# A change to a kernel

A Trainium2 kernel in Tile for eight cores. Each change is traced through the code before it is run; then its result is given, and at the end why.

## The inputs

From the reference program:

~~~python
kernel_name = 'mk_rec_standalone_d1_rec_r8_9c35a6'
_drawn_inputs = setup_float32
def setup_float32(seed: int=0):
    np.random.seed(seed)
    _w = jnp.asarray
    def _rec_inputs():
        import jax
        import jax.numpy as jnp
        _rk = jax.random.key(0)
        r_goods = -6.35064e-05 + 0.99983 * jax.random.normal(jax.random.fold_in(_rk, 1), (2048, 200, 32), jnp.float32)
        r_candidate_ad = -0.00499425 + 1.0058 * jax.random.normal(jax.random.fold_in(_rk, 2), (2048, 32), jnp.float32)
        return (r_goods, r_candidate_ad)
    r_goods, r_candidate_ad = _rec_inputs()
    def _L0_rec_setup():
        import jax, jax.numpy as jnp
        import numpy as np
        B, N, K = (1024, 200, 32)
        HID = 36
        IN_DIM = K * (K + 2)
        key = jax.random.key(0)
        ks = jax.random.split(key, 4)
        candidate_ad = jax.random.normal(ks[0], (B, K), dtype=jnp.float32)
        goods = jax.random.normal(ks[1], (B, N, K), dtype=jnp.float32)
        W1 = jax.random.normal(ks[2], (IN_DIM, HID), dtype=jnp.float32) * (1.0 / np.sqrt(IN_DIM))
        b1 = jnp.zeros((HID,), dtype=jnp.float32)
        W2 = jax.random.normal(ks[3], (HID, 1), dtype=jnp.float32) * (1.0 / np.sqrt(HID))
        b2 = jnp.zeros((1,), dtype=jnp.float32)
        return {'candidate_ad': candidate_ad, 'goods': goods, 'W1': W1, 'b1': b1, 'W2': W2, 'b2': b2}
    _L0_rec_all = _L0_rec_setup()
    _L0_rec_in = {k: v for k, v in _L0_rec_all.items() if k in ('W1', 'b1', 'W2', 'b2')}
    del _L0_rec_all
    return {'r_goods': r_goods, 'r_candidate_ad': r_candidate_ad, 'L0_rec_W1': _L0_rec_in['W1'], 'L0_rec_b1': _L0_rec_in['b1'], 'L0_rec_W2': _L0_rec_in['W2'], 'L0_rec_b2': _L0_rec_in['b2']}
def setup_float32(seed=0):
    import zlib
    import numpy as np
    out = dict(_drawn_inputs(seed))
    spreads = {'L0_rec_b1': (0.0, 0.352)}
    factors = {}
    for name, (base, spread) in spreads.items():
        noise = np.random.default_rng([zlib.crc32(name.encode()), seed]).standard_normal(out[name].shape)
        drawn = base * np.exp(spread * noise) if base else spread * noise
        out[name] = jnp.asarray(drawn.astype(out[name].dtype))
    for name, factor in factors.items():
        out[name] = (out[name] * factor).astype(out[name].dtype)
    return out
def setup_inputs():
    return {k: jnp.asarray(v).astype(jnp.bfloat16) for k, v in setup_float32(0).items()}
~~~

## The kernel

This version passes the check below.

~~~python
from concourse import mybir
import concourse.bass as bass
BF = mybir.dt.bfloat16
F32 = mybir.dt.float32
ACTF = mybir.ActivationFunctionType
ALU = mybir.AluOpType
ONES2 = 1.0019378662109375
def input_shard_spec():
    a = ("core_a", "core_b", "hbm")
    return {"r_goods": (a, None, None), "r_candidate_ad": (a, None)}
NT = 22
NG = 8
NA = 4
DG = 2
BATCHES = [(0, 5), (5, 10), (10, 15), (15, 19), (19, 21), (21, 22)]
def kernel(tc, ins, outs):
    nc = tc.nc
    goods = ins["r_goods"]
    ad = ins["r_candidate_ad"]
    W1, b1, W2, b2 = (ins["L0_rec_" + s] for s in ("W1", "b1", "W2", "b2"))
    out = outs[0]
    def dram(ap, off, dims):
        return bass.AP(tensor=ap.tensor, offset=ap.offset + off, ap=dims)
    gf = goods[:, :, :]
    with tc.sbuf_pool(name="sb", bufs=1) as sb, \
            tc.psum_pool(name="ps", bufs=1) as ps, tc.psum_pool(name="pp", bufs=3) as pp:
        L = sb.tile([96, NT, 800], BF, name="L")
        L25 = sb.tile([100, 66, 256], BF, name="L25")
        G = [sb.tile([128, 800], BF, name=f"G{i}") for i in range(NG)]
        BD = sb.tile([128, 88, 128], BF, name="BD")
        Dsb = sb.tile([96, 88, 36], BF, name="Dsb")
        Waug = sb.tile([33, 1152], BF, name="Waug")
        Whj = sb.tile([128, 36, 32], BF, name="Whj")
        Wk = sb.tile([33, 36], BF, name="Wk")
        adl = sb.tile([32, 256], BF, name="adl")
        adT = sb.tile([128, 264], BF, name="adT")
        bsb = sb.tile([22, 4, 128], BF, name="bsb")
        w2c = sb.tile([108, 1], BF, name="w2c")
        W2BD = sb.tile([108, 3], BF, name="W2BD")
        b2b = sb.tile([100, 1], BF, name="b2b")
        b2f = sb.tile([100, 1], F32, name="b2f")
        A = [sb.tile([108, 828], BF, name=f"A{i}") for i in range(NA)]
        mask1 = sb.tile([100, 4], BF, name="mask1")
        SI = sb.tile([128, 4, 32], BF, name="SI")
        w_sb = sb.tile([100, 66, 8], BF, name="w_sb")
        Wm = sb.tile([100, 66, 8, 4], BF, name="Wm")
        Y = sb.tile([128, 4, 264], BF, name="Y")
        R = sb.tile([128, 64], BF, name="R")
        every = sb.tile([128, 8, 64], BF, name="every")
        Z = sb.tile([128, 512], BF, name="Z")
        dum = sb.tile([1, 1], F32, name="dum")
        wps = ps.tile([128, 512], F32, name="wps")
        ops = ps.tile([128, 512], F32, name="ops")
        def load_L(t0, t1):
            if t0 == 0:
                nc.sync.dma_start(out=L[64:96, 0, :], in_=dram(gf, 0, [[800, 32], [1, 800]]))
            else:
                nc.sync.dma_start(out=L[:, t0:t1, :], in_=dram(gf, (12 * t0 - 8) * 6400, [[800, 96], [76800, t1 - t0], [1, 800]]))
        def load_L25(t0, t1):
            c0, c1 = max(3 * t0, 2), 3 * t1
            nc.sync.dma_start(out=L25[:, c0:c1, :], in_=dram(gf, (4 * c0 - 8) * 6400, [[256, 100], [25600, c1 - c0], [1, 256]]))
        w1f = W1[:, :]
        with tc.manual_schedule():
            nc.scalar.dma_start(out=Waug[0:32, :], in_=dram(w1f, 64 * 36, [[1152, 32], [1, 1152]]))
            nc.sync.dma_start(out=adl[:].rearrange("p (a i) -> p a i", a=8), in_=ad.rearrange("(a p) i -> p a i", p=32))
            nc.sync.dma_start(out=Waug[32:33, :], in_=dram(w1f, 32 * 36, [[1152, 1], [1, 1152]]))
            nc.scalar.dma_start(out=Wk[0:32, :], in_=W1[0:32, :])
            nc.sync.dma_start(out=Wk[32:33, :], in_=b1.rearrange("(o h) -> o h", o=1))
            load_L(0, 1)
            load_L(1, 3)
            load_L(3, 6)
            nc.vector.memset(Z[:].bitcast(F32), 0.0)
            nc.gpsimd.memset(dum[:], 0.0)
            nc.gpsimd.memset(adT[32:64, :].bitcast(F32), 0.0)
            nc.gpsimd.memset(adT[64:128, :].bitcast(F32), 0.0)
            nc.gpsimd.memset(adT[0:32, 0:8], 0.0)
            nc.gpsimd.memset(adT[32:33, :].bitcast(F32), ONES2)
            nc.vector.memset(Whj[32:64].bitcast(F32), 0.0)
            nc.vector.memset(Whj[64:128].bitcast(F32), 0.0)
            nc.scalar.activation(dum[:], dum[:], ACTF.Sigmoid)
            nc.gpsimd.memset(BD[:, 0:16, :].bitcast(F32), 0.0)
            nc.gpsimd.memset(G[0][0:64, :].bitcast(F32), 0.0)
            for i in range(NA):
                nc.gpsimd.memset(A[i][:, 800:828], 0.0)
            nc.gpsimd.memset(BD[:, 16:, :].bitcast(F32), 0.0)
            for i in range(4, NG):
                nc.gpsimd.memset(G[i][96:128, :].bitcast(F32), ONES2)
            def dummies(n, w):
                for _ in range(n):
                    nc.tensor.matmul(ops[:, 0:w], Z[:, 0:128], Z[:, 0:w], start=True, stop=True)
            dummies(5, 512)
            nc.vector.transpose(adT[0:32, 8:264], adl[:])
            nc.vector.memset(bsb[:], 0.0)
            wj = Waug[:].rearrange("p (j h) -> p h j", h=36)
            nc.vector.tensor_copy(Whj[0:33, 0:20, :], wj[:, 0:20, :])
            nc.scalar.activation(Whj[0:33, 20:36, :], wj[:, 20:36, :], ACTF.Identity)
            adk = adT[0:33].rearrange("p (t c) -> p c t", c=12)
            for k in range(4):
                for q in range(3):
                    c = 36 * (3 * k + q)
                    nc.tensor.matmul(wps[0:22, c:c + 36], adk[:, 4 * q + k, :], Wk[:], start=True, stop=True)
            nc.vector.tensor_copy(bsb[:, :, 0:108], wps[0:22, 0:432].rearrange("p (k c) -> p k c", k=4))
            for i in range(4):
                nc.vector.memset(G[i][96:128, :].bitcast(F32), ONES2)
            def bias_dma(t0, t1):
                nc.sync.dma_start(out=BD[96:97, 4 * t0:4 * t1, :].rearrange("p (t k) c -> p t k c", k=4), in_=bsb[t0:t1])
            load_L(6, 8)
            bias_dma(0, 4)
            load_L(8, 10)
            bias_dma(4, NT)
            adq = adT[:].rearrange("p (t q k) -> p q t k", q=3, k=4)
            Dv = Dsb[:].rearrange("p g h -> p h g")
            def newP():
                return pp.tile([128, 4, 256], F32, name="P")
            for h0 in range(0, 36, 10):
                m = min(10, 36 - h0)
                P = newP()
                Pf = P[:].rearrange("p (a b) c -> p a (b c)", a=2)
                for a in range(2):
                    mm = min(5, m - 5 * a)
                    if mm <= 0:
                        continue
                    hb = h0 + 5 * a
                    for i in range(mm):
                        for q in range(3):
                            nc.tensor.matmul(Pf[32 * q:32 * q + 32, a, i * 88:i * 88 + 88], Whj[:, hb + i, :], adq[:, q], start=True, stop=True)
                    i_ = Pf[0:96, a, 0:88 * mm].rearrange("p (h g) -> p h g", g=88)
                    if hb in (10, 25):
                        nc.vector.tensor_copy(Dv[:, hb:hb + mm, :], i_)
                    else:
                        nc.scalar.activation(Dv[:, hb:hb + mm, :], i_, ACTF.Identity)
            dummies(6, 256)
            def diag(t0, t1, engs):
                for q in range(3):
                    o = BD[32 * q:32 * q + 32, 4 * t0:4 * t1, 36 * q:36 * q + 36].bitcast(F32)
                    i = Dsb[32 * q:32 * q + 32, 4 * t0:4 * t1, :].bitcast(F32)
                    if engs[q] is nc.scalar:
                        nc.scalar.activation(o, i, ACTF.Copy)
                    else:
                        engs[q].tensor_copy(o, i)
            def tr(T):
                g = G[T % NG]
                if T == 0:
                    nc.vector.transpose(g[64:96, :], L[64:96, 0, :])
                else:
                    nc.vector.transpose(g[0:96, :], L[:, T, :])
            def mm1(T):
                P = newP()
                g = G[T % NG][:].rearrange("p (nn k ng) -> p k ng nn", k=4, ng=8)
                for k in range(4):
                    nc.tensor.matmul(P[:, k, 0:200], BD[:, 4 * T + k, :], g[:, k], start=True, stop=True)
                a = A[T % NA]
                nc.scalar.activation(a[:, 0:800].rearrange("p (nn k n) -> p k nn n", nn=8, k=4),
                                     P[0:108, :, 0:200].rearrange("p k (n nn) -> p k nn n", nn=8), ACTF.Sigmoid)
            def mm2(T, bi):
                t0, _ = BATCHES[bi]
                a = A[T % NA]
                base = (bi % 2) * 256 + (T - t0) * 24
                wv = wps[:, base:base + 24].rearrange("p (q nn) -> p nn q", nn=8)
                for nn in range(8):
                    nc.tensor.matmul(wv[:, nn, :], a[:, nn * 100:nn * 100 + 128], W2BD[:], start=True, stop=True)
            def evac_w(bi, last=False):
                t0, t1 = BATCHES[bi]
                n = 24 * (t1 - t0)
                c0, c1 = 3 * t0, 3 * t1
                base = (bi % 2) * 256
                m = 8 * (c1 - c0)
                wo = Wm[:, c0:c1].rearrange("p c n k -> p (c n) k")
                mk = mask1[:].unsqueeze(1).to_broadcast([100, m, 4])
                if last:
                    nc.vector.scalar_tensor_tensor(out=wo, in0=wps[0:100, base:base + n].unsqueeze(2).to_broadcast([100, m, 4]),
                                                   scalar=b2f[:, 0:1], in1=mk, op0=ALU.add, op1=ALU.mult)
                    return
                nc.scalar.activation(w_sb[:, c0:c1, :], wps[0:100, base:base + n].rearrange("p (c n) -> p c n", n=8), ACTF.Identity, bias=b2f[:, 0:1])
                nc.gpsimd.tensor_tensor(out=wo, in0=w_sb[:, c0:c1, :].rearrange("p c n -> p (c n)").unsqueeze(2).to_broadcast([100, m, 4]),
                                        in1=mk, op=ALU.mult)
            def mm3(bi):
                t0, t1 = BATCHES[bi]
                c0, c1 = 3 * t0, 3 * t1
                base = (bi % 2) * 256
                for c in range(max(c0, 2), c1):
                    o = ops[:, base + 16 * (c - c0):base + 16 * (c - c0) + 16]
                    for hf in range(2):
                        nc.tensor.matmul(o, L25[:, c, 128 * hf:128 * hf + 128],
                                         Wm[:, c, 4 * hf:4 * hf + 4, :].rearrange("p n k -> p (n k)"), start=(hf == 0), stop=(hf == 1))
            def evac_y(bi):
                t0, t1 = BATCHES[bi]
                c0, c1 = 3 * t0, 3 * t1
                base = (bi % 2) * 256
                a0 = max(c0, 2)
                nc.vector.tensor_copy(Y[:, :, 4 * a0:4 * c1].rearrange("p n (c k) -> p c n k", k=4),
                                      ops[:, base + 16 * (a0 - c0):base + 16 * (c1 - c0)].rearrange("p (c n k) -> p c n k", n=4, k=4))
            tr(0)
            tr(1)
            diag(0, DG, [nc.scalar, nc.vector, nc.vector])
            tr(2)
            tr(3)
            diag(DG, 6, [nc.gpsimd] * 3)
            diag(6, 12, [nc.gpsimd] * 3)
            diag(12, NT, [nc.gpsimd] * 3)
            nc.sync.dma_start(out=w2c[:], in_=dram(W2[:, :], 0, [[0, 3], [1, 36], [1, 1]]))
            nc.sync.dma_start(out=b2b[:], in_=dram(b2[:], 0, [[0, 100], [1, 1]]))
            nc.gpsimd.affine_select(out=W2BD[:], in_=w2c[:].to_broadcast([108, 3]), pattern=[[-36, 3]], compare_op=ALU.is_ge, fill=0.0, base=0, channel_multiplier=1)
            nc.gpsimd.affine_select(out=W2BD[:], in_=W2BD[:], pattern=[[36, 3]], compare_op=ALU.is_ge, fill=0.0, base=35, channel_multiplier=-1)
            nc.gpsimd.memset(mask1[:], 1.0)
            nc.gpsimd.affine_select(out=mask1[:], in_=mask1[:], pattern=[[-25, 4]], compare_op=ALU.is_ge, fill=0.0, base=0, channel_multiplier=1)
            nc.gpsimd.affine_select(out=mask1[:], in_=mask1[:], pattern=[[25, 4]], compare_op=ALU.is_ge, fill=0.0, base=24, channel_multiplier=-1)
            nc.gpsimd.tensor_copy(b2f[:], b2b[:])
            nc.gpsimd.memset(SI[:], 0.0)
            nc.gpsimd.affine_select(out=SI[:], in_=SI[:], pattern=[[-32, 4], [-1, 32]], compare_op=ALU.not_equal, fill=1.0, base=0, channel_multiplier=1)
            load_L(10, 14)
            load_L25(0, 5)
            load_L(14, 18)
            load_L25(5, 10)
            load_L(18, 22)
            for b in BATCHES[2:]:
                load_L25(*b)
            batch_of = {t: i for i, b in enumerate(BATCHES) for t in range(*b)}
            end_of = {b[1] - 1: i for i, b in enumerate(BATCHES)}
            pend = []
            ypend = []
            nb = len(BATCHES)
            for s in range(NT + 2):
                if 4 <= s + 4 < NT:
                    tr(s + 4)
                if s < NT:
                    mm1(s)
                T = s - 2
                if pend and pend[0][0] == s:
                    bi = pend.pop(0)[1]
                    mm3(bi)
                    ypend.append((s + 4, bi))
                if ypend and ypend[0][0] == s:
                    evac_y(ypend.pop(0)[1])
                if T >= 0:
                    mm2(T, batch_of[T])
                    if T in end_of:
                        bi = end_of[T]
                        if bi >= nb - 2:
                            for _, y in ypend:
                                evac_y(y)
                            ypend = []
                            for _, y in pend:
                                mm3(y)
                                evac_y(y)
                            pend = []
                        evac_w(bi, last=bi >= nb - 2)
                        if bi >= nb - 2:
                            mm3(bi)
                            evac_y(bi)
                        else:
                            pend.append((s + 3, bi))
            Yv = Y[:, :, 8:264].rearrange("p n (b t) -> p n t b", t=2)
            for hf in range(2):
                for n in range(4):
                    nc.tensor.matmul(wps[:, 256 + 32 * hf:256 + 32 * hf + 32], Yv[:, n, hf, :], SI[:, n, :], start=(n == 0), stop=(n == 3))
            nc.vector.tensor_copy(R[:], wps[:, 256:320])
        with tc.collective(replica_groups=[list(range(8))], shared_outs=[every[:]], sems=1) as cc:
            (recv,) = cc.sems
            cc.remote_dma_broadcast_einops(every[:], R[:], remote_sem=recv, repeat="R p f -> S p R f")
            cc.wait_inc(recv, 16, acquire=[every[:]])
        nc.sync.dma_start(out=out[:, :].flatten().rearrange("(r p f) -> p r f", r=8, p=128), in_=every[:])
~~~

## The check

Each version is built for the chip and then run in the instruction-level simulator with its race detector on. The run must end, and the outputs must be finite and agree with the reference within bounds. A version can fail by a data race, a semaphore race, a deadlock, NaN or inf, wrong values, a read of memory that it has not written, or a refusal by the build. The simulator fills memory that was never written with NaN and refuses most reads of bytes that still belong to an earlier tile. Tile gives a tile its slot at its first write; tiles of one tag take their slots in the order in which the code first writes them, while other ready work may be reordered; a deadlock over slots is found when the kernel is built.

## Change 1, to the kernel above

~~~diff
--- before.py
+++ after.py
@@ -1,3 +1,4 @@
+from contextlib import ExitStack
 from concourse import mybir
 import concourse.bass as bass
 BF = mybir.dt.bfloat16
@@ -23,7 +24,7 @@
         return bass.AP(tensor=ap.tensor, offset=ap.offset + off, ap=dims)
     gf = goods[:, :, :]
     with tc.sbuf_pool(name="sb", bufs=1) as sb, \
-            tc.psum_pool(name="ps", bufs=1) as ps, tc.psum_pool(name="pp", bufs=3) as pp:
+            tc.psum_pool(name="ps", bufs=1) as ps:
         L = sb.tile([96, NT, 800], BF, name="L")
         L25 = sb.tile([100, 66, 256], BF, name="L25")
         G = [sb.tile([128, 800], BF, name=f"G{i}") for i in range(NG)]
@@ -49,8 +50,8 @@
         every = sb.tile([128, 8, 64], BF, name="every")
         Z = sb.tile([128, 512], BF, name="Z")
         dum = sb.tile([1, 1], F32, name="dum")
-        wps = ps.tile([128, 512], F32, name="wps")
-        ops = ps.tile([128, 512], F32, name="ops")
+        wp = [ps.tile([128, 5, 3, 8], F32, name=f"wp{i}") for i in range(2)]
+        op = [ps.tile([128, 256], F32, name=f"op{i}") for i in range(2)]
         def load_L(t0, t1):
             if t0 == 0:
                 nc.sync.dma_start(out=L[64:96, 0, :], in_=dram(gf, 0, [[800, 32], [1, 800]]))
@@ -60,7 +61,7 @@
             c0, c1 = max(3 * t0, 2), 3 * t1
             nc.sync.dma_start(out=L25[:, c0:c1, :], in_=dram(gf, (4 * c0 - 8) * 6400, [[256, 100], [25600, c1 - c0], [1, 256]]))
         w1f = W1[:, :]
-        with tc.manual_schedule():
+        with ExitStack() as es, tc.manual_schedule():
             nc.scalar.dma_start(out=Waug[0:32, :], in_=dram(w1f, 64 * 36, [[1152, 32], [1, 1152]]))
             nc.sync.dma_start(out=adl[:].rearrange("p (a i) -> p a i", a=8), in_=ad.rearrange("(a p) i -> p a i", p=32))
             nc.sync.dma_start(out=Waug[32:33, :], in_=dram(w1f, 32 * 36, [[1152, 1], [1, 1152]]))
@@ -87,49 +88,50 @@
                 nc.gpsimd.memset(G[i][96:128, :].bitcast(F32), ONES2)
             def dummies(n, w):
                 for _ in range(n):
-                    nc.tensor.matmul(ops[:, 0:w], Z[:, 0:128], Z[:, 0:w], start=True, stop=True)
-            dummies(5, 512)
+                    nc.tensor.matmul(op[0][:, 0:w], Z[:, 0:128], Z[:, 0:w], start=True, stop=True)
+            dummies(10, 256)
+            def gones(i, eng):
+                eng.memset(G[i][96:128, :].bitcast(F32), ONES2)
+            gones(0, nc.vector)
             nc.vector.transpose(adT[0:32, 8:264], adl[:])
             nc.vector.memset(bsb[:], 0.0)
             wj = Waug[:].rearrange("p (j h) -> p h j", h=36)
             nc.vector.tensor_copy(Whj[0:33, 0:20, :], wj[:, 0:20, :])
+            gones(1, nc.vector)
+            gones(2, nc.vector)
             nc.scalar.activation(Whj[0:33, 20:36, :], wj[:, 20:36, :], ACTF.Identity)
             adk = adT[0:33].rearrange("p (t c) -> p c t", c=12)
-            for k in range(4):
-                for q in range(3):
-                    c = 36 * (3 * k + q)
-                    nc.tensor.matmul(wps[0:22, c:c + 36], adk[:, 4 * q + k, :], Wk[:], start=True, stop=True)
-            nc.vector.tensor_copy(bsb[:, :, 0:108], wps[0:22, 0:432].rearrange("p (k c) -> p k c", k=4))
-            for i in range(4):
-                nc.vector.memset(G[i][96:128, :].bitcast(F32), ONES2)
+            adq = adT[:].rearrange("p (t q k) -> p q t k", q=3, k=4)
+            Dv = Dsb[:].rearrange("p g h -> p h g")
             def bias_dma(t0, t1):
                 nc.sync.dma_start(out=BD[96:97, 4 * t0:4 * t1, :].rearrange("p (t k) c -> p t k c", k=4), in_=bsb[t0:t1])
-            load_L(6, 8)
-            bias_dma(0, 4)
-            load_L(8, 10)
-            bias_dma(4, NT)
-            adq = adT[:].rearrange("p (t q k) -> p q t k", q=3, k=4)
-            Dv = Dsb[:].rearrange("p g h -> p h g")
+            with tc.psum_pool(name="dp", bufs=4) as dp:
+                P = dp.tile([128, 512], F32, name="D")
+                for k in range(4):
+                    for q in range(3):
+                        c = 36 * (3 * k + q)
+                        nc.tensor.matmul(P[0:22, c:c + 36], adk[:, 4 * q + k, :], Wk[:], start=True, stop=True)
+                nc.vector.tensor_copy(bsb[:, :, 0:108], P[0:22, 0:432].rearrange("p (k c) -> p k c", k=4))
+                gones(3, nc.vector)
+                load_L(6, 8)
+                bias_dma(0, 4)
+                load_L(8, 10)
+                bias_dma(4, NT)
+                for hb in range(0, 36, 5):
+                    m = min(5, 36 - hb)
+                    P = dp.tile([128, 512], F32, name="D")
+                    for i in range(m):
+                        for q in range(3):
+                            nc.tensor.matmul(P[32 * q:32 * q + 32, i * 88:i * 88 + 88], Whj[:, hb + i, :], adq[:, q], start=True, stop=True)
+                    i_ = P[0:96, 0:88 * m].rearrange("p (h g) -> p h g", g=88)
+                    if hb in (5, 15, 25):
+                        nc.vector.tensor_copy(Dv[:, hb:hb + m, :], i_)
+                    else:
+                        nc.scalar.activation(Dv[:, hb:hb + m, :], i_, ACTF.Identity)
+                dummies(8, 256)
+            pp = es.enter_context(tc.psum_pool(name="pp", bufs=2))
             def newP():
                 return pp.tile([128, 4, 256], F32, name="P")
-            for h0 in range(0, 36, 10):
-                m = min(10, 36 - h0)
-                P = newP()
-                Pf = P[:].rearrange("p (a b) c -> p a (b c)", a=2)
-                for a in range(2):
-                    mm = min(5, m - 5 * a)
-                    if mm <= 0:
-                        continue
-                    hb = h0 + 5 * a
-                    for i in range(mm):
-                        for q in range(3):
-                            nc.tensor.matmul(Pf[32 * q:32 * q + 32, a, i * 88:i * 88 + 88], Whj[:, hb + i, :], adq[:, q], start=True, stop=True)
-                    i_ = Pf[0:96, a, 0:88 * mm].rearrange("p (h g) -> p h g", g=88)
-                    if hb in (10, 25):
-                        nc.vector.tensor_copy(Dv[:, hb:hb + mm, :], i_)
-                    else:
-                        nc.scalar.activation(Dv[:, hb:hb + mm, :], i_, ACTF.Identity)
-            dummies(6, 256)
             def diag(t0, t1, engs):
                 for q in range(3):
                     o = BD[32 * q:32 * q + 32, 4 * t0:4 * t1, 36 * q:36 * q + 36].bitcast(F32)
@@ -155,41 +157,37 @@
             def mm2(T, bi):
                 t0, _ = BATCHES[bi]
                 a = A[T % NA]
-                base = (bi % 2) * 256 + (T - t0) * 24
-                wv = wps[:, base:base + 24].rearrange("p (q nn) -> p nn q", nn=8)
+                wv = wp[bi % 2][:, T - t0]
                 for nn in range(8):
-                    nc.tensor.matmul(wv[:, nn, :], a[:, nn * 100:nn * 100 + 128], W2BD[:], start=True, stop=True)
+                    nc.tensor.matmul(wv[:, :, nn], a[:, nn * 100:nn * 100 + 128], W2BD[:], start=True, stop=True)
             def evac_w(bi, last=False):
                 t0, t1 = BATCHES[bi]
-                n = 24 * (t1 - t0)
                 c0, c1 = 3 * t0, 3 * t1
-                base = (bi % 2) * 256
+                wv = wp[bi % 2][0:100, 0:t1 - t0].rearrange("p t q n -> p (t q n)")
                 m = 8 * (c1 - c0)
                 wo = Wm[:, c0:c1].rearrange("p c n k -> p (c n) k")
                 mk = mask1[:].unsqueeze(1).to_broadcast([100, m, 4])
                 if last:
-                    nc.vector.scalar_tensor_tensor(out=wo, in0=wps[0:100, base:base + n].unsqueeze(2).to_broadcast([100, m, 4]),
+                    nc.vector.scalar_tensor_tensor(out=wo, in0=wv.unsqueeze(2).to_broadcast([100, m, 4]),
                                                    scalar=b2f[:, 0:1], in1=mk, op0=ALU.add, op1=ALU.mult)
                     return
-                nc.scalar.activation(w_sb[:, c0:c1, :], wps[0:100, base:base + n].rearrange("p (c n) -> p c n", n=8), ACTF.Identity, bias=b2f[:, 0:1])
+                nc.scalar.activation(w_sb[:, c0:c1, :], wv.rearrange("p (c n) -> p c n", n=8), ACTF.Identity, bias=b2f[:, 0:1])
                 nc.gpsimd.tensor_tensor(out=wo, in0=w_sb[:, c0:c1, :].rearrange("p c n -> p (c n)").unsqueeze(2).to_broadcast([100, m, 4]),
                                         in1=mk, op=ALU.mult)
             def mm3(bi):
                 t0, t1 = BATCHES[bi]
                 c0, c1 = 3 * t0, 3 * t1
-                base = (bi % 2) * 256
                 for c in range(max(c0, 2), c1):
-                    o = ops[:, base + 16 * (c - c0):base + 16 * (c - c0) + 16]
+                    o = op[bi % 2][:, 16 * (c - c0):16 * (c - c0) + 16]
                     for hf in range(2):
                         nc.tensor.matmul(o, L25[:, c, 128 * hf:128 * hf + 128],
                                          Wm[:, c, 4 * hf:4 * hf + 4, :].rearrange("p n k -> p (n k)"), start=(hf == 0), stop=(hf == 1))
             def evac_y(bi):
                 t0, t1 = BATCHES[bi]
                 c0, c1 = 3 * t0, 3 * t1
-                base = (bi % 2) * 256
                 a0 = max(c0, 2)
                 nc.vector.tensor_copy(Y[:, :, 4 * a0:4 * c1].rearrange("p n (c k) -> p c n k", k=4),
-                                      ops[:, base + 16 * (a0 - c0):base + 16 * (c1 - c0)].rearrange("p (c n k) -> p c n k", n=4, k=4))
+                                      op[bi % 2][:, 16 * (a0 - c0):16 * (c1 - c0)].rearrange("p (c n k) -> p c n k", n=4, k=4))
             tr(0)
             tr(1)
             diag(0, DG, [nc.scalar, nc.vector, nc.vector])
@@ -251,10 +249,11 @@
                         else:
                             pend.append((s + 3, bi))
             Yv = Y[:, :, 8:264].rearrange("p n (b t) -> p n t b", t=2)
+            Rp = newP()[:, 0, 0:64]
             for hf in range(2):
                 for n in range(4):
-                    nc.tensor.matmul(wps[:, 256 + 32 * hf:256 + 32 * hf + 32], Yv[:, n, hf, :], SI[:, n, :], start=(n == 0), stop=(n == 3))
-            nc.vector.tensor_copy(R[:], wps[:, 256:320])
+                    nc.tensor.matmul(Rp[:, 32 * hf:32 * hf + 32], Yv[:, n, hf, :], SI[:, n, :], start=(n == 0), stop=(n == 3))
+            nc.vector.tensor_copy(R[:], Rp)
         with tc.collective(replica_groups=[list(range(8))], shared_outs=[every[:]], sems=1) as cc:
             (recv,) = cc.sems
             cc.remote_dma_broadcast_einops(every[:], R[:], remote_sem=recv, repeat="R p f -> S p R f")
~~~

### Trace

1. The diff, in order.
 - `ExitStack` is imported; pool `pp` (3 slots of 4 KiB) leaves the outer `with`.
 - `wps` and `ops` become `wp[0..1]` of [128, 5, 3, 8] and `op[0..1]` of [128, 256], F32, in `ps`.
 - `with ExitStack() as es, tc.manual_schedule()` opens the body.
 - Dummies go to `op[0]`, 10 at width 256; `gones` moves the ones memsets of G0 to G3.
 - The bias product and the 36 D matmul groups move into pool `dp`, tag D, 4 slots of [128, 512]; readers are spread over vector and scalar.
 - `pp` opens after `dp` closes, with bufs=2.
 - `mm2`, `evac_w`, `mm3` and `evac_y` index `wp[bi % 2]` and `op[bi % 2]`.
 - The final sum goes into `newP()[:, 0, 0:64]`.

2. PSUM space. There are 8 banks of 2 KiB per partition. A `wp` tile has 5·3·8·4 = 480 bytes and an `op` tile 1024 bytes; each is padded to a bank, so `ps` takes 4 under four distinct names. `dp` takes 4·2048 bytes = 4 banks, for 8 in total. After `dp` closes, `pp` takes 2·4096 bytes = 4 banks, again 8. If both pools were open together, 12 banks would be needed. The `with ... as dp` block ends before `es.enter_context(tc.psum_pool(name="pp", bufs=2))`, so they are not. The sum fits exactly.

3. Does bank reuse from `dp` to `pp` leave an unordered access? The first P is written in `mm1(0)`. In the `hb` loop the D readers are `tensor_copy` on vector for hb = 5, 15, 25 and `activation` on scalar for the others. Tile generates releases that depend on all accessors, so the new pool's first writes wait for them. Those readers all precede `mm1(0)` in code and depend only on D matmuls, which precede it on the tensor queue. No cycle forms. Every P reader takes `P[0:108, :, 0:200]`, which `mm1` has written on 128 partitions for all four k, so no old D byte is read.

4. The D tiles by hand. Tile 0 is the bias product: columns 36·(3k+q), last 396 to 432, inside 512; the copy reads 0:432 on partitions 0:22, all written. Tiles 1 to 8 are hb = 0, 5, ..., 35. For hb = 0, m = 5, columns 0:440 are written on partitions 0:96 by the three q slices, and 0:440 is read. For hb = 15, an earlier tile's slot returns; the bias copy comes earlier on vector. For hb = 35, m = 1, columns 0:88 are written and read. h values 0 to 35 are covered once, so every `Dsb` element has a writer. Each matmul has `start=True` and nothing accumulates, so cleared written-bits are harmless.

5. Are the ones rows still written before use? `gones(0)`, `gones(1)`, `gones(2)` and `gones(3)` all run on vector before `tr(0)`. They cover [96:128] of G0 to G3; G4 to G7 keep their gpsimd memsets. The transposes touch 0:96 or 64:96, and `G[0][0:64]` remains zeroed on gpsimd. All four survive the move.

6. The dummies write `op[0][:, 0:256]` from `Z[:, 0:256]`, 256 F32 columns, exactly the tile. Z is 512 wide and zeroed earlier. The later eight are tensor-only and end in queue order before `mm3(0)`, whose first matmul per column group has start set.

7. `mm2` layout. `wv = wp[bi % 2][:, T - t0]` is [128, 3, 8] and `wv[:, :, nn]` is [128, 3] with step 8. The old view `p (q nn) -> p nn q` wrote the same order, q outer. The operands are [108, 128] and [108, 3], giving 128 by 3. At nn = 7 the stationary slice is 700:828, with 800:828 zeroed on gpsimd. T - t0 is at most 4 (T = 4, 9, 14), inside dimension 5.

8. `evac_w` flattens `wp[...][0:100, 0:t1 - t0]` to 24·(t1-t0) columns. For batch 0 this is 120; for batch 5 it is 24, and m = 8·(66-63) = 24. All entries read were written by `mm2` in that batch. The `last` form has one PSUM tensor and one SBUF tensor starting at partition 0, so vector's limit of one PSUM tensor input, which the Trainium skill states on its PSUM page, holds.

9. `mm3` and `evac_y`. With c - c0 at most 14, columns end at 240, below 256. Batch 0 starts at c = 2, column 32, and `evac_y` reads 32:240. The two halves of each column group are adjacent on the tensor queue, so no other `start=True` in that bank intervenes. The Trainium skill's PSUM page makes this matter, since a first matmul clears a whole bank's bits. Parity indexing equals the old half-bank base, and splitting banks removes old sharing between engines.

10. Can two P slots deadlock? `mm1(2)` needs slot 0, freed by the sigmoid of T = 0, coded two trips before. `mm1(21)` needs the sigmoid of 19. A sigmoid at T waits for `mm2(T-4)`, coded in trip T-2. Scalar's `evac_w` waits for `mm2` of the same trip, already ahead of the next `mm1`. Every wait points to earlier code.

11. The final P is allocation 23, slot 0, released by the sigmoid of T = 20. Columns 0:32 then 32:64 are each a complete four-matmul group; the second group's start clears bits, not data. Yv slices are [128, 128], SI slices [128, 32], and `tensor_copy(R[:], Rp)` reads 0:64, all written. R is [128, 64].

12. Pool exits: `es` is the outer context, so `pp` closes after the schedule and before the collective, inside `ps`. Nesting is last in, first out. Opening and closing `dp` inside the manual schedule is the one new builder use; no printed line refuses it.

13. Weighing: no fault is established. The riskiest new access is the first `mm1` write into banks that `dp` held, closed by the end of the `dp` block and the release that depends on all D readers. The forecast is a pass.

Verdict before the run: it passes the check (chance of passing: 86 in 100).

### Result

The version passed the check.

## Why change 1 passed

A near version read memory that it had not written, or went out of bounds:

~~~text
concourse.bass_interp.WorkerFailure: Worker process crashed during simulation: 1 (exit code 1), 2 (exit code 1), 3 (exit code 1), 4 (exit code 1), 5 (exit code 1), 6 (exit code 1), 7 (exit code 1), 8 (exit code 1)
Worker 1 raised RuntimeError: Attempt to read data for sbuf tensor G0_102 (id: 8) accessed memory that's partially uninitialized
(The other workers' errors are in this exception's `raised`, and on stderr.)
~~~

From that version to this one:

~~~diff
--- before.py
+++ after.py
@@ -91,8 +91,13 @@
                     nc.tensor.matmul(op[0][:, 0:w], Z[:, 0:128], Z[:, 0:w], start=True, stop=True)
             dummies(10, 256)
+            def gones(i, eng):
+                eng.memset(G[i][96:128, :].bitcast(F32), ONES2)
+            gones(0, nc.vector)
             nc.vector.transpose(adT[0:32, 8:264], adl[:])
             nc.vector.memset(bsb[:], 0.0)
             wj = Waug[:].rearrange("p (j h) -> p h j", h=36)
             nc.vector.tensor_copy(Whj[0:33, 0:20, :], wj[:, 0:20, :])
+            gones(1, nc.vector)
+            gones(2, nc.vector)
             nc.scalar.activation(Whj[0:33, 20:36, :], wj[:, 20:36, :], ACTF.Identity)
             adk = adT[0:33].rearrange("p (t c) -> p c t", c=12)
@@ -108,4 +113,5 @@
                         nc.tensor.matmul(P[0:22, c:c + 36], adk[:, 4 * q + k, :], Wk[:], start=True, stop=True)
                 nc.vector.tensor_copy(bsb[:, :, 0:108], P[0:22, 0:432].rearrange("p (k c) -> p k c", k=4))
+                gones(3, nc.vector)
                 load_L(6, 8)
                 bias_dma(0, 4)
~~~

The change takes the four ones memsets out of the block that follows the bias copy, so `G[0]` to `G[3]` need another writer for partitions 96 to 127 before `mm1` uses each whole tile as its moving operand, `g[:, k]` over 128 partitions. `tr` cannot supply them: it writes `g[64:96, :]` for T = 0 and `g[0:96, :]` otherwise. In this version `gones(0, nc.vector)` to `gones(3, nc.vector)` do it, all ahead of `tr(0)` and `mm1(0)`. `G[0][0:64, :]` stays zeroed on gpsimd, and G4 to G7 keep the loop `for i in range(4, NG)`.

The near version lacks exactly these calls and the helper. There nothing writes `G[0][96:128, :]`, and the simulator stopped on `sbuf tensor G0_102`, "partially uninitialized". The message does not name the reading instruction; it is likely `mm1(0)`, the first to read those rows. G1 to G3 would lack the same rows (not run past G0). The deciding rule is the check's, for the operands of a plain matmul: no read of bytes never written.

The PSUM re-partition also holds by the code: four banks in `ps`, and four in `dp`, whose block closes before `pp` takes two slots of two banks. Every column read from a D, P, `wp` or `op` tile was written first.

On a chip. No chip run of this version is shown, and a pass in the simulator leaves that open.

The trace in hindsight. Step 5 decided it: it listed G0 to G3 against the `gones` calls and found rows 96 to 127 written before use, the point on which the near version fell. Step 5 holds throughout. Step 3 is false in one sentence: not every P reader takes `P[0:108, :, 0:200]`, since the final `nc.vector.tensor_copy(R[:], Rp)` reads columns 0:64 on all 128 partitions; they are all written, as step 11 says. Step 12 is false that `dp` is the one new builder use: `pp` is also opened inside the manual schedule, through `es`. Neither slip changes the verdict. The pass settles step 12's doubt that opening and closing `dp` inside the manual schedule might be refused, and step 3's about `pp` reusing the banks of `dp`. Steps 3 and 12 leaned on pool behaviour that the printed lines do not show.

To carry over. When a change moves initialising memsets out of a block that it rewrites, check for each tile of a rotating list that every partition the matmul reads still has a writer before that tile's first use.
